# A change to a kernel

A Trainium2 kernel in raw Bass. Each change is traced through the code before it is run; then its result is given, and at the end why.

## The inputs

From the reference program:

~~~python
kernel_name = 'mk_gnn_ffn_d4_gnn_r32_202eb6'
~~~

The reference program's inputs, by name, type and shape:

~~~text
x: float32 [3125, 256]
src: int32 [50000]
dst: int32 [50000]
L0_gnn_W: float32 [256, 256]
L0_gnn_att_src: float32 [4, 64]
L0_gnn_att_dst: float32 [4, 64]
L0_gnn_bias: float32 [256]
L0_ffn_router_w: float32 [8, 256]
L0_ffn_w1: float32 [8, 256, 256]
L0_ffn_b1: float32 [8, 256]
L0_ffn_w2: float32 [8, 256, 256]
L0_ffn_b2: float32 [8, 256]
L1_gnn_W1: float32 [256, 256]
L1_gnn_a1_src: float32 [4, 64]
L1_gnn_a1_dst: float32 [4, 64]
L1_gnn_W2: float32 [256, 256]
L1_gnn_a2_src: float32 [1, 256]
L1_gnn_a2_dst: float32 [1, 256]
L1_ffn_U_i: float32 [256, 256]
L1_ffn_V_i: float32 [256, 256]
L1_ffn_b_i: float32 [256]
L1_ffn_U_f: float32 [256, 256]
L1_ffn_V_f: float32 [256, 256]
L1_ffn_b_f: float32 [256]
L1_ffn_U_c: float32 [256, 256]
L1_ffn_V_c: float32 [256, 256]
L1_ffn_b_c: float32 [256]
L1_ffn_U_o: float32 [256, 256]
L1_ffn_V_o: float32 [256, 256]
L1_ffn_b_o: float32 [256]
L2_gnn_W1: float32 [256, 256]
L2_gnn_b1: float32 [256]
L2_gnn_W2: float32 [256, 256]
L2_gnn_b2: float32 [256]
L2_gnn_W3: float32 [256, 256]
L2_gnn_b3: float32 [256]
L2_ffn_Wr: float32 [256, 8]
L2_ffn_br: float32 [8]
L2_ffn_ln_g: float32 [8, 256]
L2_ffn_ln_b: float32 [8, 256]
L2_ffn_W1: float32 [8, 256, 1024]
L2_ffn_b1: float32 [8, 1024]
L2_ffn_W2: float32 [8, 1024, 256]
L2_ffn_b2: float32 [8, 256]
L3_gnn_W: float32 [256, 256]
L3_ffn_Wg: float32 [256, 8]
L3_ffn_bg: float32 [8]
L3_ffn_W1: float32 [8, 256, 512]
L3_ffn_b1: float32 [8, 512]
L3_ffn_W2: float32 [8, 512, 256]
L3_ffn_b2: float32 [8, 256]
~~~

## The kernel

This version passes the check below. Parts that the changes do not touch are left out, as marked.

~~~python
import concourse.bass as bass
from concourse import mybir
from contextlib import ExitStack, contextmanager
N, E, D = 3125, 50000, 256
P, T = 125, 25
HUGE = 1.0e30
CAP = 3.0e38
TOL = 2.0 ** -18
EPS = 1e-5
W, FOLD, ROWE = 17, 782, 3070
SLOTS = 56
ROWS, LINE, LIST = 4 * W, 32 * 5, 96 * 5
GROUPS = [range(4 * g, min(4 * g + 4, T)) for g in range(7)]
PAIRS = [range(t, min(t + 2, T)) for t in range(0, T, 2)]
# ... lines 15 to 18 left out
class Sig:
    def __init__(self, sem):
        self.sem, self.count, self.base = sem, 0, 0
    def by(self, k=1, times=1):
        self.count += k * times
        return self.sem, k
    def at(self, n):
        return self.sem, self.base + n
    def now(self):
        return self.sem, self.count
class Bodies:
    def __init__(self, block):
        self.block, self.given = block, set()
# ... lines 32 to 42 left out
    def sync(self, fn):
        return self.body("sync", self.block.sync, fn)
# ... lines 45 to 49 left out
class Core:
    def __init__(self, nc, a):
        self.nc, self.a = nc, a
        self.signals, self.spare, self.tensors, self.way = {}, {}, 0, "main"
    def sig(self, name, kind=""):
        key = self.way + kind, name
        if key not in self.signals:
            spare = self.spare.setdefault(self.way + kind, [])
            self.signals[key] = spare.pop() if spare else Sig(self.nc.alloc_semaphore(f"{self.way}{kind}_{name}"))
        s = self.signals[key]
        s.base = s.count
        return s
    def over(self):
        for kind in ("", "_soft", "_token"):
            for key in [x for x in self.signals if x[0] == self.way + kind]:
                self.spare.setdefault(self.way + kind, []).append(self.signals.pop(key))
    def token(self, name):
        return self.sig(name, "_token")
    def softs(self, name, n):
        return [self.sig(f"{name}{i}", "_soft") for i in range(n)]
# ... lines 70 to 77 left out
    def sb(self, ctx, shape, dt=f32):
        self.tensors += 1
        return ctx.enter_context(self.nc.sbuf_tensor(f"sb{self.tensors}", shape, dt))
# ... lines 81 to 84 left out
def two_starts(e, out, src, sig):
    for lo, hi in ((0, 112), (112, P)):
        e.dma_start(out[lo:hi], src[lo:hi]).then_inc(*sig.by(16))
# ... lines 88 to 91 left out
class LayerNorm:
    def __init__(self, k, ctx, src, dst, tag="ln", loaded=None):
        self.loaded = loaded
        self.src, self.dst, self.k = src, dst, k
        self.st, self.mv, self.rs = k.sb(ctx, [P, T, 6]), k.sb(ctx, [P, T, 2]), k.sb(ctx, [P, T, 2])
        self.both, self.apart = k.sb(ctx, [P, T, 2]), k.sb(ctx, [P, T])
        self.stats, self.root, self.normed = k.sig(tag + "_stats"), k.sig(tag + "_root"), k.sig(tag + "_normed")
# ... lines 99 to 128 left out
    def scalar(self, e):
        e.wait_ge(*self.stats.at(5))
        e.activation(self.rs[:, :, 0], self.mv[:, :, 1], ACT.Sqrt, scale=1.0 / D,
                     bias=self.k.epsc[0:P, :]).then_inc(*self.root.by())
    def scalar_rows(self, e):
        e.wait_ge(*self.stats.at(8))
        for t in range(T):
            e.activation(self.dst[:, t, :], self.src[:, t, :], ACT.Identity, scale=self.rs[:, t, 1:2],
                         bias=self.rs[:, t, 0:1]).then_inc(*self.normed.by())
# ... lines 138 to 151 left out
    def __init__(self, k, src, XT, normed=None, banks=8):
        self.k, self.src, self.XT, self.normed, self.banks = k, src, XT, normed, banks
        self.full = k.sig("xt_full")
        self.out = [k.sig("xt_low"), k.sig("xt_high")]
# ... lines 156 to 191 left out
    def __init__(self, k, turned, w, loaded):
        self.k, self.turned, self.w, self.loaded = k, turned, w, loaded
        self.full = k.sig("rows_full")
        self.out = [k.sig("rows_even"), k.sig("rows_odd")]
# ... lines 196 to 202 left out
        for i, ts in enumerate(PAIRS):
# ... lines 204 to 234 left out
        self.over = [k.sb(c, [P, 400]) for _ in range(3)]
# ... lines 236 to 242 left out
        self.part, self.flags = k.sb(c, [128, 1]), k.sb(c, [1, 2])
        self.pad, self.bad, self.full = k.sb(c, [8, 1095]), k.sb(c, [P, 2]), k.sb(c, [1, T])
# ... lines 245 to 248 left out
        self.floats, self.lasts, self.rows_set, self.counted, self.tallied, self.summed, self.placed, self.vs = (
            k.sig(s) for s in ("dst_floats", "lasts_spread", "rows_set", "begins_counted", "edges_tallied",
                               "edges_summed", "begins_placed", "vstep"))
        self.found_in = k.softs("found_in", 5)
    def sync(self, e):
        dst = self.k.a["dst"]
        e.dma_start(self.de[:, :], dst.rearrange("(p c) -> p c", p=P)).then_inc(*self.dst_in.by(16))
        e.dma_start(self.se[:, :], self.k.a["src"].rearrange("(p c) -> p c", p=P)).then_inc(*self.src_in.by(16))
# ... lines 257 to 307 left out
        vs, rec, sf, over = self.vs, self.rec, self.sf, self.over
# ... lines 309 to 345 left out
        vs, over = self.vs, self.over
# ... lines 347 to 396 left out
        self.k, self.odd, self.id16, self.last = k, odd, id16, T - 3 + odd
# ... lines 398 to 506 left out
    def sync(self, e, t):
        m = self.order(t)
        e.wait_ge(*self.neg_made.at(m + 1))
        two_starts(e, self.k.NEG[t], self.mask[:, :], self.neg_out)
        e.wait_ge(*self.cols_out.at(7 * (m + 1)))
        two_starts(e, self.k.ADJ16[t], self.cols[:, :, :].rearrange("p t i -> p (t i)"), self.adj_out)
# ... lines 513 to 515 left out
class InverseRoots:
    def __init__(self, k, ctx):
        self.k, self.tmp = k, k.sb(ctx, [P, T, 3])
        self.vs, self.summed, self.rooted = k.sig("root_step"), k.sig("deg_ready"), k.sig("deg_rooted")
# ... lines 520 to 534 left out
class Heads:
    def __init__(self, k, ctx, turned, WT, WN, AB, H, C, HA, SD):
        self.k, self.turned, self.H, self.C, self.HA, self.SD = k, turned, H, C, HA, SD
        self.inputs = (WT, WN, AB)
# ... lines 539 to 544 stand in the diff
    def sync(self, e):
        for t, ap, s in zip((self.wn[:, :, :], self.ab[:, :, :], self.w[:, :, 0:D]),
                            (self.inputs[1], self.inputs[2], self.inputs[0]),
                            (self.wn_in, self.ab_in, self.w_in)):
            e.dma_start(t, ap.rearrange("(k p) n -> p k n", p=128)).then_inc(*s.by(16))
    def ones(self):
        return self.HA[:, :, 0:self.terms].rearrange("p t (h c) -> p t h c", c=self.C + 1)
    def gpsimd(self, e):
        e.memset(self.ones()[:, :, :, self.C:self.C + 1], 1.0).then_inc(*self.ones_set.by())
# ... lines 554 to 562 left out
    def scalar_first(self, e):
        e.wait_ge(*self.wa_full.at(1))
        src = self.k.PS[:, 7, 0:128].rearrange("p (x n) -> p x n", x=2)[:, :, 0:2 * self.H]
        e.activation(self.w[:, :, D:self.n], src, ACT.Copy).then_inc(*self.wa_out.by())
    def banks(self, i):
        return (6 + 2 * i) % 8
    def tensor(self, e, ahead=None):
        k = self.k
        e.wait_ge(*self.w_in.at(16))
        for i, ts in enumerate(PAIRS):
# ... lines 573 to 583 left out
            m.then_inc(*self.full.by())
# ... lines 585 to 587 left out
        for i, ts in enumerate(PAIRS):
# ... lines 589 to 599 left out
class ToTable:
    def __init__(self, k, heads):
        self.k, self.heads, self.out = k, heads, k.sig("table_out")
    def sync(self, e):
        h = self.heads
        rows = self.k.HR.rearrange("(t p) c -> p t c", p=P)
        for i0, i1 in ((0, 4), (4, 7), (7, 10), (10, 12), (12, 13)):
            t0, t1 = 2 * i0, min(2 * i1, T)
            e.wait_ge(*h.out.at(i1))
            two_starts(e, rows[:, t0:t1, :], h.HA[:, t0:t1, 0:h.terms + h.H], self.out)
# ... lines 610 to 614 left out
        ioP, part = k.sb(ctx, [128, P], bf16), k.sb(ctx, [128, T])
# ... lines 616 to 628 left out
        terms, part9 = k.sb(ctx, [128, W, 9]), k.sb(ctx, [P, 9])
# ... lines 630 to 1063 left out
class CloseFirst:
    def __init__(self, k, ctx, bias):
        self.k, self.bias = k, bias
        self.rec, self.o, self.o2 = (k.sb(ctx, [P, 4, n]) for n in (1, 64, 64))
    def signals(self, k):
        self.vs, self.o_made, self.low_made, self.low_exp = (
            k.sig(s) for s in ("vstep", "o_made", "low_made", "low_exp"))
# ... lines 1071 to 1081 left out
    def scalar(self, e, b):
        e.wait_ge(*self.o_made.at(b + 1))
        e.activation(self.o2[:, :, :], self.o[:, :, :], ACT.Relu, scale=-1.0).then_inc(*self.low_made.by())
        e.wait_ge(*self.low_made.now())
        e.activation(self.o2[:, :, :], self.o2[:, :, :], ACT.Exp, scale=-1.0).then_inc(*self.low_exp.by())
# ... lines 1087 to 1093 left out
class CloseSecond:
    def __init__(self, k, ctx, H1):
        self.H1, self.rec = H1, k.sb(ctx, [P, 4, 1])
    def signals(self, k):
        self.vs = k.sig("vstep")
# ... lines 1099 to 1112 left out
SETS = [range(0, 6), range(6, 12), range(12, 18), range(18, 25)]
class Counts:
    SLOTS = [0, 6, 0, 6]
    def __init__(self, k, ctx):
        self.k, self.flat = k, k.sb(ctx, [P, 13 * N + 1], f16)
        self.ADS = self.flat[:, 0:13 * N].rearrange("p (n c) -> p n c", c=N)
# ... lines 1119 to 1131 stand in the diff
        self.k = k
        flat = H1[:, :, :].rearrange("p t d -> p (t d)")
        self.SR, self.R1 = flat[:, 0:N], flat[:, N:2 * N]
        self.M, self.c1, self.c2, self.s2, self.s8 = (k.sb(ctx, [P, T]) for _ in range(5))
        self.negs = [k.sb(ctx, [P, N], bf16) for _ in range(3)]
    def beside(self, heads, turned):
        self.heads, self.turned = heads, turned
        self.signals()
    def signals(self):
        k = self.k
        self.neg_in, self.neg_used = k.sigs("neg_in", 3), k.sig("neg_used")
        self.source_full, self.source_out = k.sig("source_rows_full"), k.sig("source_rows_out")
        self.vs, self.own_set = k.sig("ahead_step"), k.sig("own_terms_set")
        self.own_full, self.own_out = k.sig("own_rows_full"), k.sig("own_rows_out")
    def sync(self, e, bs):
        for b in bs:
            if b >= 3:
                e.wait_ge(*self.neg_used.at(b - 2))
            two_starts(e, self.negs[b % 3][:, :], self.k.NEG[b], self.neg_in[b % 3])
# ... lines 1151 to 1153 left out
        for g, ts in enumerate(GROUPS):
# ... lines 1155 to 1163 left out
        for g, ts in enumerate(GROUPS):
# ... lines 1165 to 1168 left out
    def scalar_own(self, e):
        heads = self.heads
        e.wait_ge(*heads.out.at(13))
# ... lines 1172 to 1175 left out
        for g, ts in enumerate(GROUPS):
# ... lines 1177 to 1181 left out
        for g, ts in enumerate(GROUPS):
# ... lines 1183 to 1192 left out
    def vector_terms(self, e, x, seen, SD, vs, done):
        lo, hi = SETS[x][0], SETS[x][-1] + 1
# ... lines 1195 to 1203 left out
    def vector(self, e, SD):
# ... lines 1205 to 1207 left out
        e.wait_ge(*self.heads.terms_out.at(1))
        self.vector_terms(e, 0, len(self.FIRST), SD, self.vs, None)
def dense_attention(k, counts, ahead, HA, SD, H1):
    nc = k.nc
    with ExitStack() as ctx:
        ahead.signals()
        R1, c2, s2, s8, held = ahead.R1, ahead.c2, ahead.s2, ahead.s8, len(SETS[0])
# ... lines 1215 to 1219 left out
        ads_in, vs, max_set = k.sigs("ads_in", 2), k.sig("vstep"), k.sig("max_set")
# ... lines 1221 to 1225 left out
        with k.block() as block:
            @block.sync
            def _(e):
                def load_masks(bs):
                    for b in bs:
                        if b >= held + 3:
# ... lines 1232 to 1245 stand in the diff
                    x, ts = halves[q]
                    if q % 2 == 0 and x > 0:
# ... lines 1248 to 1269 left out
            def _(e):
                def read_half(q):
                    x, ts = halves[q]
                    lo, n = 4 * P * (q % 2), len(ts) * P
                    e.wait_ge(*half_full.at(q + 1))
                    e.activation(R2[x % 2][:, lo:lo + n], k.bank(7, n, P), ACT.Copy).then_inc(*half_read.by())
                for u in range(len(units) + 3):
                    if u < len(units):
                        x, j = units[u]
                        lo, n = span(x)
# ... lines 1280 to 1288 left out
                        e.activation(work[u % 7][:, 0:n], R1[:, lo:lo + n], ACT.Relu,
                                     bias=s8[:, j:j + 1]).then_inc(*relued.by())
                    if u >= 3:
                        x, j = units[u - 3]
                        lo, n = span(x)
# ... lines 1294 to 1297 left out
            def _(e):
# ... lines 1299 to 1309 left out
                for u in range(len(units) + 3):
                    if u < len(units):
                        x, j = units[u]
                        lo, n = span(x)
# ... lines 1314 to 1530 left out
    for value, way in ((0, "listed"), (1, "unlisted")):
# ... lines 1532 to 1536 left out
    counts = {s: s.count for spare in k.spare.values() for s in spare}
# ... lines 1538 to 1622 left out
def gat_stage(k, bias, src, WT, WN, AB, H, C, HA, SD, counts=None, ahead=None):
    first = bias is not None
    nc, a = k.nc, k.a
    with ExitStack() as c:
        XT = k.sb(c, [128, 2, N])
        norm = None
        if src is None:
            XN = k.sb(c, [P, T, D])
# ... lines 1631 to 1633 left out
        turned = Transposed(k, src, XT, norm.normed if norm else None)
        heads = Heads(k, c, turned, a[WT], a[WN], a[AB], H, C, HA, SD)
# ... lines 1636 to 1639 left out
        with k.block() as block:
            @block.sync
            def _(e):
                if first:
                    edges.sync(e)
                heads.sync(e)
# ... lines 1646 to 1654 stand in the diff
                        two_starts(e, k.X[:, t:t + 5, :], rows[:, t:t + 5, :], x_in[t // 5])
                    edges.sync_next(e)
                    e.dma_start(bias[:, :], broadcast_row(a["L0_gnn_bias"], P)).then_inc(*bias_in.by(16))
# ... lines 1658 to 1666 left out
            def _(e):
                heads.gpsimd(e)
                if first:
                    edges.gpsimd(e)
                    e.wait_ge(*norm.normed.at(T))
                    e.tensor_tensor(k.X[:, :, :], k.X[:, :, :], src[:, :, :], ALU.add)
            @block.tensor
            def _(e):
# ... lines 1675 to 1687 left out
                if first:
                    e.wait_ge(*heads.out.at(13))
# ... lines 1690 to 1720 left out
def recurrence(k, HS, XN):
    nc = k.nc
    with ExitStack() as ctx:
        XG = k.sb(ctx, [128, L, 6, NC])
        V = k.sb(ctx, [128, 2, 6, 128])
# ... lines 1726 to 1743 left out
    def __init__(self, k, ctx, XG, HS, V):
        self.k, self.XG, self.HS, self.V = k, XG, HS, V
        self.H = [k.sb(ctx, [128, 2, NC + 1]) for _ in range(2)]
        self.C = [k.sb(ctx, [128, 2, NC + 1]) for _ in range(2)]
        self.Cs, self.Gt = k.sb(ctx, [128, 2, NC]), k.sb(ctx, [128, 6, NC])
        self.t1, self.t2, self.t3 = (k.sb(ctx, [128, 2, NC]) for _ in range(3))
        self.df, self.ft, self.go_on = k.sb(ctx, [128, 4]), k.sb(ctx, [1, 2]), k.sb(ctx, [1, 1], i32)
# ... lines 1751 to 1888 left out
        XT = k.sb(c, [128, 2, N])
# ... lines 1890 to 1893 left out
        turned = Transposed(k, XN, XT, norm.normed)
        u_in, v_in, b_in = k.sig("u_in"), k.sig("v_in"), k.sig("b_in")
        full, biased = k.sig("gate_full"), [k.sig("gate_biased_even"), k.sig("gate_biased_odd")]
        items = [(g, m6) for g in range(7) for m6 in range(6)]
# ... lines 1898 to 1950 left out
        ordered, full, added = k.sig("ordered"), k.sig("order_full"), k.sig("order_added")
# ... lines 1952 to 1979 left out
class Convolution:
    RING = 9
    GROUPS = [range(t, min(t + 4, T)) for t in range(0, T, 4)]
    JOINT = [range(0, 2), range(2, 6), range(6, 10), range(10, 13)]
    SLOT = [3, 4] + [i + 5 for i in range(2, 13)]
    def __init__(self, k, ctx, XN, weights, biases, dis, loops, HS=None, room=None):
        self.k, self.weights, self.biases, self.dis, self.loops = k, weights, biases, dis, loops
        self.layers = n = len(weights)
        self.XN, self.HS = XN, HS
        self.hi, self.lo = ([k.sb(ctx, [P, T, D], f16)] for _ in range(2))
# ... lines 1990 to 2002 left out
        self.bias = [k.sb(ctx, [128, D]) for _ in biases]
# ... lines 2004 to 2013 left out
        self.st, self.mv, self.rs = k.sb(ctx, [P, T, 6]), k.sb(ctx, [P, T, 2]), k.sb(ctx, [P, T, 2])
# ... lines 2015 to 2138 left out
        ts = self.GROUPS[g]
# ... lines 2140 to 2233 left out
    def scalar_root(self, e, g):
        t0, t1 = self.tiles(g)
        e.wait_ge(*self.joined.at(5 * g + 4))
        e.activation(self.rs[:, t0:t1, 0], self.mv[:, t0:t1, 1], ACT.Sqrt, scale=1.0 / D,
                     bias=self.k.epsc[0:P, :]).then_inc(*self.rooted.by())
# ... lines 2239 to 2259 left out
        e.activation(y, y, ACT.Relu, bias=self.columns[:, n, h:h + 1]).then_inc(*self.yt_out.by())
    def scalar_rows(self, e, u):
        n, t, r = u // T, u % T, u - T
        e.wait_ge(*self.multiplied.at(r + 1))
        if t == 0:
            e.wait_ge(*self.scale_made.at(n))
        e.activation(self.hi[n % 2][:, t, :], self.k.PS[0:P, 4 + u % 2, 0:D], ACT.Copy,
                     scale=self.there[n % 2][:, t:t + 1]).then_inc(*self.hi_out.by())
# ... lines 2268 to 2347 left out
        firsts, ends = [self.SLOT[g[0]] for g in self.JOINT], [g[-1] + 1 for g in self.JOINT]
# ... lines 2349 to 2423 left out
        ts = self.GROUPS[g]
# ... lines 2425 to 2477 left out
    def run(self):
        with self.k.block() as block:
            block.sync(self.sync)
            block.gpsimd(self.gpsimd)
            block.tensor(self.tensor)
            block.scalar(self.scalar)
            block.vector(self.vector)
class UnlistedConvolution:
    def __init__(self, k, ctx, Y):
        self.k, self.Y = k, Y
        self.XT, self.HS = k.sb(ctx, [128, 2, N]), k.sb(ctx, [P, T, D])
# ... lines 2489 to 2538 left out
def recurrence_and_convolutions(k, XN):
    with ExitStack() as c:
        room = k.sb(c, [128, T * D])
        HS = room[:, 0:2 * N].rearrange("p (s x c) -> p s x c", s=L, x=2)
# ... lines 2543 to 2550 left out
def convolutions(k, XN, HS, room):
# ... lines 2552 to 2556 left out
    def any_order():
        with ExitStack() as c:
            Y = k.sb(c, [P, T, D])
# ... lines 2560 to 2581 left out
def last_convolution(k, XN):
# ... lines 2583 to 2586 left out
    def any_order():
        with ExitStack() as c:
            Y = k.sb(c, [P, T, D])
# ... lines 2590 to 2597 left out
            conv.layer(a["L3_gnn_W"], k.dis1, LayerNorm(k, c, k.X, Y), None, finish)
        normalised(k, XN)
# ... lines 2600 to 2620 stand in the diff
        if c == 0:
            e.wait_ge(*self.got_in[p].at(64))
        for t in self.tiles(p):
            if c > 0:
                e.wait_ge(*self.used[0].at(t + 1))
            e.scalar_tensor_tensor(self.k.X[:, t, :], self.got[c][:, t, :], self.weight[c][:, t:t + 1],
                                   self.k.X[:, t, :], ALU.mult, ALU.add).then_inc(*self.used[c].by())
    def vector_stats(self, e, p):
        ts = self.tiles(p)
# ... lines 2630 to 2644 left out
    def scalar_root(self, e, p):
        t0, t1 = self.tiles(p)[0], self.tiles(p)[-1] + 1
        e.wait_ge(*self.spread.at(p + 1))
        e.activation(self.rs[:, t0:t1, 0], self.mv[:, t0:t1, 1], ACT.Sqrt, scale=1.0 / D,
                     bias=self.k.epsc[0:P, :]).then_inc(*self.rooted.by())
    def vector_root(self, e, p):
        t0, t1 = self.tiles(p)[0], self.tiles(p)[-1] + 1
        e.wait_ge(*self.rooted.at(p + 1))
        e.reciprocal(self.rs[:, t0:t1, 1], self.rs[:, t0:t1, 0]).then_inc(*self.inverse.by())
        e.wait_ge(*self.step.at(4 * p + 4))
# ... lines 2655 to 2667 stand in the diff
            for t in PAIRS[i]:
                m = e.tensor_scalar(self.XN[:, t, :], self.k.X[:, t, :], self.rs[:, t, 1:2], self.rs[:, t, 0:1],
                                    ALU.mult, ALU.add)
            m.then_inc(*self.last_normed.by())
    def turned(self, i):
# ... lines 2673 to 2734 stand in the diff
            if p > 0:
                self.vector_root(e, p - 1)
            self.vector_add(e, p, 1)
            self.vector_stats(e, p)
        self.vector_root(e, 4)
# ... lines 2740 to 2752 stand in the diff
             self.xt_full, self.xt_out, self.last_xt_out) = (
                k.sig(x) for x in ("part_stats", "part_step", "part_spread", "part_rooted", "part_inverse",
# ... lines 2755 to 2763 left out
class Keep:
    def __init__(self, k, ctx, hid, W1, W2, CC, scale, weight=None):
        self.k, self.hid, self.W1, self.W2, self.CC = k, hid, W1, W2, CC
        self.nh, self.width = hid // 128, hid // 128 + (4 if scale else 0)
        self.expert = k.sb(ctx, [128, SLOTS], i32)
        self.source, self.target = k.sb(ctx, [128, SLOTS], i32), k.sb(ctx, [128, SLOTS], i32)
        self.weight = weight or [k.sb(ctx, [P, T]) for _ in range(2)]
        self.L, self.O1, self.O2, self.K = (k.sb(ctx, [P, T, 8]) for _ in range(4))
        self.s1, self.b2s = k.sb(ctx, [P, T, 1]), k.sb(ctx, [128, 8, D])
        self.w1, self.w2 = k.sb(ctx, [128, 8, 2, hid]), k.sb(ctx, [128, 8, self.nh, D])
        self.consts = k.sb(ctx, [128, 8, self.width])
        self.w1_in, self.w2_in, self.con_in, self.b2_in = (
            k.sig(x) for x in ("w1_in", "w2_in", "con_in", "b2_in"))
    def sync(self, e, b2):
        e.dma_start(self.consts[:, :, :], self.CC.rearrange("(e p) w -> p e w", p=128)).then_inc(*self.con_in.by(16))
        e.dma_start(self.b2s[:, :, :].rearrange("p e n -> p (e n)"),
                    broadcast_row(b2.rearrange("e n -> (e n)"), 128)).then_inc(*self.b2_in.by(16))
# ... lines 2781 to 2793 stand in the diff
        return self.w2[:, 4:8, :, :].rearrange("p e k n -> p (e k n)")[:, 0:2 * N].rearrange("p (h n) -> p h n", h=2)
    def signals(self):
        self.ws, self.logits_made, self.logits_exp = (
            self.k.sig(x) for x in ("weight_step", "router_logits", "router_exp"))
# ... lines 2798 to 2834 left out
    def loaded(self, e):
        e.wait_ge(*self.w1_in.at(128))
        e.wait_ge(*self.con_in.at(16))
        e.wait_ge(*self.b2_in.at(16))
class Routing:
    def __init__(self, k, ctx, turned, Wr, bias, keep):
        self.k, self.turned, self.Wr, self.bias, self.keep = k, turned, Wr, bias, keep
        self.wr, self.br = k.sb(ctx, [128, 2, 128]), k.sb(ctx, [P, 8])
        self.K, self.R, self.io, self.s1 = keep.K, k.sb(ctx, [P, T, 8]), k.sb(ctx, [P, 8]), keep.s1
        self.wr_in, self.br_in, self.numbered = k.sig("wr_in"), k.sig("br_in"), k.sig("numbered")
        self.vs, self.full = k.sig("vstep"), k.sig("logits_full")
    def sync(self, e):
        e.dma_start(self.wr[:, :, 0:8], self.Wr.rearrange("(k p) n -> p k n", p=128)).then_inc(*self.wr_in.by(16))
        if self.bias is not None:
            e.dma_start(self.br[:, :], broadcast_row(self.bias, P)).then_inc(*self.br_in.by(16))
# ... lines 2850 to 2852 left out
    def tensor(self, e, g):
# ... lines 2854 to 2861 left out
        m.then_inc(*self.full.by())
# ... lines 2863 to 2875 left out
    def vector(self, e):
# ... lines 2877 to 2879 left out
        e.wait_ge(*self.full.at(7))
# ... lines 2881 to 2886 left out
        self.best(e, L, O1)
        e.wait_ge(*vs.now())
# ... lines 2889 to 2896 stand in the diff
        self.ones = k.sb(ctx, [P, 128], bf16)
        self.run = [k.sb(ctx, [128, T, 8]) for _ in range(2)]
        self.tot = k.sb(ctx, [128, T, 8])
        self.steps, self.order, self.part = k.sb(ctx, [128, T]), k.sb(ctx, [128, SLOTS]), k.sb(ctx, [128, 1])
        self.number, self.spot, self.rest = k.sb(ctx, [P, 2 * T]), k.sb(ctx, [128, 128]), k.sb(ctx, [128, SLOTS])
        self.over, self.nt = k.sb(ctx, [128, 8, T]), k.sb(ctx, [128, 8])
# ... lines 2903 to 2910 left out
        self.hot_set, self.inverted = k.sig("hot_set"), k.sig("inverted")
        self.number_set, self.part_set = k.sig("number_set"), k.sig("part_set")
    def gpsimd(self, e):
# ... lines 2914 to 2923 left out
        iota(e, self.part[:, :], [[0, 1]], up=1).then_inc(*self.tri_set.by())
    def tensor(self, e):
# ... lines 2926 to 2937 left out
        m.then_inc(*self.inverted.by())
    def scalar(self, e):
        e.wait_ge(*self.number_set.at(1))
        e.activation(self.hot_q[:, 0, :, :], self.hot_q[:, 0, :, :], ACT.Copy,
                     scale=self.part[0:P, 0:1]).then_inc(*self.part_set.by())
    def vector(self, e):
        k, vs, keep, te, place, tmp, sf = (self.k, self.vs, self.keep, self.te, self.place, self.tmp, self.sf)
# ... lines 2945 to 2956 left out
        run = self.run[1]
# ... lines 2958 to 2960 left out
        e.tensor_tensor(self.tot[:, :, :], run[:, :, :], all8, ALU.subtract).then_inc(*vs.by())
# ... lines 2962 to 2991 left out
                        ALU.bitwise_and).then_inc(*vs.by())
        e.wait_ge(*vs.now())
# ... lines 2994 to 3009 stand in the diff
                            ALU.is_equal).then_inc(*self.hot_set.by())
        u, second, none = self.u, self.second, self.none
        e.wait_ge(*self.inverted.at(1))
        e.tensor_copy(u[:, :], k.PS[:, 7, SLOTS:2 * SLOTS]).then_inc(*vs.by())
# ... lines 3014 to 3016 left out
        e.scalar_tensor_tensor(u[:, :], k.PS[:, 7, 0:SLOTS], float(T), u[:, :], ALU.mult, ALU.add).then_inc(*vs.by())
# ... lines 3018 to 3025 left out
        e.tensor_tensor(keep.target[:, :], none[:, :], u[:, :], ALU.add).then_inc(*vs.by())
        e.wait_ge(*vs.now())
        e.tensor_scalar(keep.source[:, :], second[:, :], 0.0, None, ALU.max).then_inc(*vs.by())
def experts(k, keep, room, hid, scale, norm, out, joined):
    nc = k.nc
    nh, nb, width = keep.nh, (hid + 511) // 512, keep.width
    with ExitStack() as ctx:
# ... lines 3033 to 3048 left out
        if joined:
            got = None
        elif hid < 1024:
            got = k.sb(ctx, [P, 5, 2, 5, D])
        else:
# ... lines 3054 to 3060 stand in the diff
        stored = k.sig("stored")
        keep.signals()
        best = k.YT[0:2 * N, :].rearrange("(c p t) d -> p c t d", p=P, c=2)
        def hidden(n, c):
            return k.PS[:, 1 + nb * (n % 2) + c // 4, (c % 4) * 128:(c % 4) * 128 + 128]
        with k.block() as block:
# ... lines 3067 to 3076 stand in the diff
                if out is not None:
                    rows = out.rearrange("(t p) d -> p t d", p=P)
                    for n, ts in enumerate(parts):
                        e.wait_ge(*used.at(10 * (n + 1)))
                        two_starts(e, rows[:, ts[0]:ts[-1] + 1, :], k.X[:, ts[0]:ts[-1] + 1, :], stored)
                    e.wait_ge(*stored.now())
            @block.gpsimd
            def _(e):
                for i in range(-3, SLOTS + 2):
                    n = i + 3
                    if n < SLOTS:
                        if n >= 4:
                            e.wait_ge(*row_turned.at(n - 3))
                        e.indirect_dma_start(rows[n % 4][:, :], None, k.XR,
                                             indirect(keep.source[:, n:n + 1])).then_inc(*row_in[n % 4].by(16))
                    n = i - 2
                    if 0 <= n < SLOTS:
                        e.wait_ge(*y_out.at(n + 1))
                        e.indirect_dma_start(k.YT, indirect(keep.target[:, n:n + 1]), ys[n % 4][:, :],
                                             None).then_inc(*y_stored[n % 4].by(16))
# ... lines 3097 to 3134 left out
            def _(e):
                keep.loaded(e)
                value = {}
                for i in range(SLOTS + 2):
# ... lines 3139 to 3165 left out
                    if 0 <= n < SLOTS:
                        v = value.pop(n)
                        e.wait_ge(*down_full.at(n + 1))
                        if n >= 4:
                            e.wait_ge(*y_stored[n % 4].at(16 * (n // 4)))
# ... lines 3171 to 3175 left out
                e.wait_ge(*keep.ws.now())
                for n, ts in enumerate(parts):
                    e.wait_ge(*got_in[n].at(64))
# ... lines 3179 to 3198 left out
def mixture(k, XW, made, hid, W1, Wr, bias, norm, b2, CC, W2, residual, twice,
            out=None, joined=None):
    nc, a = k.nc, k.a
    with ExitStack() as ctx:
        keep = Keep(k, ctx, hid, a[W1], a[W2], a[CC], twice, joined.weight if joined else None)
        with ExitStack() as c:
            XN, XT = XW[0:P, :, :], keep.turned_rows(c)
            first = None if made else LayerNorm(k, c, k.X, XN)
            turned = Transposed(k, XN, XT, first.normed if first else None, banks=6)
            second = LayerNorm(k, c, XN, XN, "ln2") if twice else None
            last = second if second else first
# ... lines 3210 to 3218 stand in the diff
                    routing.sync(e)
                    keep.sync(e, a[b2])
                    if k.listed and hid == 256:
# ... lines 3222 to 3224 left out
                    for t0 in range(0, T, 5):
                        if last:
                            e.wait_ge(*last.normed.at(t0 + 5))
# ... lines 3228 to 3234 stand in the diff
                def _(e):
                    routing.gpsimd(e)
                    placed.gpsimd(e)
                    if residual:
                        e.wait_ge(*first.normed.at(T))
# ... lines 3240 to 3254 left out
                def _(e):
# ... lines 3256 to 3258 left out
                        turned.vector(e, second.vector_stats if second else None)
                    if second:
                        second.vector(e, rows=False, counted=first is None)
                    routing.vector(e)
                    e.wait_ge(*routing.vs.now())
                    placed.vector(e)
        k.over()
        experts(k, keep, XW, hid, twice, norm, out, joined)
        if not joined:
            k.over()
def program(nc, a):
    k = Core(nc, a)
    with ExitStack() as top:
        k.ADJ16 = nc.dram_tensor("adj16", (T, P, N), f16).ap()
        k.NEG = nc.dram_tensor("neg", (T, P, N), bf16).ap()
# ... lines 3274 to 3283 left out
        k.early = [Sig(nc.alloc_semaphore(s)) for s in ("counts_early", "later_counts_early")]
        k.first_out = [Sig(nc.alloc_semaphore(s)) for s in ("first_neg_out", "first_adj_out")]
        k.unlisted = 0
        k.PS = top.enter_context(nc.psum_tensor("ps", [128, 8, 512], f32))
        k.X = k.sb(top, [P, T, D])
        k.ident, k.ones, k.epsc = k.sb(top, [128, 128]), k.sb(top, [128, 128]), k.sb(top, [128, 1])
        k.deg, k.dis0, k.dis1 = (k.sb(top, [P, T]) for _ in range(3))
        k.redo = k.sb(top, [1, 1], i32)
        k.at = k.sb(top, [128, T], i32)
# ... lines 3293 to 3300 left out
        def rest():
# ... lines 3302 to 3305 left out
            with ExitStack() as c0:
                H1 = k.sb(c0, [P, T, D])
                with ExitStack() as c:
# ... lines 3309 to 3318 stand in the diff
                    counts = Counts(k, c)
                    ahead = Ahead(k, c, H1) if k.listed else None
                    gat_stage(k, None, H1, "L1_gnn_W2T", "L1_gnn_W2", "L1_gnn_AB2", 1, 256, HB, SD, counts, ahead)
                    attention_layer_three(k, counts, ahead, HB, SD, H1)
            with ExitStack() as c:
                XN = k.sb(c, [128, T, D])
# ... lines 3325 to 3327 left out
            with ExitStack() as c:
                XN = k.sb(c, [128, T, D])
# ... lines 3330 to 3345 left out
    for name, key in (("L0_gnn_WT", "L0_gnn_W"), ("L1_gnn_W1T", "L1_gnn_W1"), ("L1_gnn_W2T", "L1_gnn_W2"),
                      ("L0_ffn_router_wT", "L0_ffn_router_w")):
# ... lines 3348 to 3376 left out
~~~

## The check

Each version is built for the chip and then run in the instruction-level simulator with its race detector on. The run must end, and the outputs must be finite and agree with the reference within bounds. A version can fail by a data race, a semaphore race, a deadlock, NaN or inf, wrong values, a read of memory that it has not written, or a refusal by the build. The simulator fills memory that was never written with NaN and refuses most reads of bytes that still belong to an earlier tile.

## Change 1, to the kernel above

~~~diff
--- before.py
+++ after.py
@@ -539,6 +539,9 @@
         self.n, self.terms = D + 2 * H, H * (C + 1)
         self.w, self.wn = k.sb(ctx, [128, 2, self.n]), k.sb(ctx, [128, 2, D])
         self.ab = k.sb(ctx, [128, 2, 2 * H])
+        self.signals()
+    def signals(self):
+        k = self.k
         self.w_in, self.wn_in, self.ab_in = k.sig("w_in"), k.sig("wn_in"), k.sig("ab_in")
         self.wa_full, self.wa_out, self.ones_set = k.sig("wa_full"), k.sig("wa_out"), k.sig("ones_set")
         self.full, self.out, self.terms_out = k.sig("rows_full"), k.sig("rows_out"), k.sig("terms_out")
@@ -1119,13 +1122,14 @@
         self.early = k.early
         for s in k.early:
             s.count = 0
-    def load(self, e, x, sig):
+    def load(self, e, x, sig, lo=0, hi=7):
         for n, t in enumerate(SETS[x]):
-            two_starts(e, self.ADS[:, self.SLOTS[x] + n, :], self.k.ADJ16[t], sig)
+            if lo <= n < hi:
+                two_starts(e, self.ADS[:, self.SLOTS[x] + n, :], self.k.ADJ16[t], sig)
     def of(self, x, j):
         return self.ADS[:, self.SLOTS[x]:self.SLOTS[x] + len(SETS[x]), j * P:j * P + P]
-    def sync(self, e, x):
-        self.load(e, x, self.early[x])
+    def sync(self, e, x, lo=0, hi=7):
+        self.load(e, x, self.early[x], lo, hi)
 class Ahead:
     FIRST = SETS[0]
     def __init__(self, k, ctx, H1):
@@ -1232,14 +1236,19 @@
                             e.wait_ge(*ahead.neg_used.at(b - held - 2))
                         two_starts(e, ahead.negs[b % 3][:, :], k.NEG[b], ahead.neg_in[b % 3])
                 load_masks(range(held, held + 3))
-                counts.sync(e, 1)
-                load_masks(range(held + 3, 15))
+                for n in range(3):
+                    counts.sync(e, 1, 2 * n, 2 * n + 2)
+                    load_masks([held + 3 + n])
+                load_masks(range(12, 15))
                 e.wait_ge(*masked.at(T))
-                counts.load(e, 2, ads_in[0])
-                load_masks(range(15, 21))
+                for n in range(3):
+                    counts.load(e, 2, ads_in[0], 2 * n, 2 * n + 2)
+                    load_masks([15 + n])
+                load_masks(range(18, 21))
                 e.wait_ge(*masked.at(2 * T))
-                counts.load(e, 3, ads_in[1])
-                load_masks(range(21, T))
+                for n in range(4):
+                    counts.load(e, 3, ads_in[1], 2 * n, 2 * n + 2)
+                    load_masks([21 + n])
             @block.tensor
             def _(e):
                 def spread_half(q):
@@ -1646,9 +1655,11 @@
                 if ahead:
                     ahead.sync(e, range(0, 3))
                 if counts:
-                    counts.sync(e, 0)
+                    counts.sync(e, 0, 0, 3)
                 if ahead:
                     ahead.sync(e, range(3, len(SETS[0])))
+                if counts:
+                    counts.sync(e, 0, 3)
                 if first:
                     rows = a["x"].rearrange("(t p) d -> p t d", p=P)
                     for t in range(0, T, 5):
@@ -2600,21 +2611,25 @@
     either(k, listed, any_order)
 class JoinedFront:
     PARTS = [range(0, 2), range(2, 5), range(5, 8), range(8, 11), range(11, 13)]
-    def __init__(self, k, ctx, got):
-        self.k, self.ctx, self.got = k, ctx, got
+    def __init__(self, k, ctx, got, WT, WN, AB, SD):
+        self.k, self.got = k, got
         self.weight = [k.sb(ctx, [P, T]) for _ in range(2)]
         self.ys = [k.sb(ctx, [128, D]) for _ in range(4)]
+        self.heads = Heads(k, ctx, None, k.a[WT], k.a[WN], k.a[AB], 4, 64, None, SD)
+    def begin(self, got_in):
+        self.got_in = got_in
+        self.heads.signals()
     def tiles(self, p):
         return range(PAIRS[self.PARTS[p][0]][0], PAIRS[self.PARTS[p][-1]][-1] + 1)
-    def sync(self, e):
+    def sync_ahead(self, e):
         self.heads.sync(e)
-        for s in self.y_stored:
-            e.wait_ge(*s.at(16 * (SLOTS // 4)))
+    def sync_rows(self, e):
         best = self.k.YT[0:2 * N, :].rearrange("(c p t) d -> p c t d", p=P, c=2)
         for p in range(5):
             t0, t1 = self.tiles(p)[0], self.tiles(p)[-1] + 1
             for c in range(2):
                 two_starts(e, self.got[c][:, t0:t1, :], best[:, c, t0:t1, :], self.got_in[p])
+    def sync(self, e):
         self.table.sync(e)
         self.table.sync_end(e)
     def vector_add(self, e, p, c):
@@ -2655,13 +2670,13 @@
         e.wait_ge(*self.inverse.at(2 * p + 1))
         e.scalar_tensor_tensor(self.rs[:, t0:t1, 0], self.mv[:, t0:t1, 0], -1.0, self.rs[:, t0:t1, 1], ALU.mult,
                                ALU.mult).then_inc(*self.inverse.by())
-    def scalar_rows(self, e, p):
+    def scalar_rows(self, e, i):
+        p = [n for n, part in enumerate(self.PARTS) if i in part][0]
         e.wait_ge(*self.inverse.at(2 * p + 2))
-        for i in self.PARTS[p]:
-            for t in PAIRS[i]:
-                m = e.activation(self.XN[:, t, :], self.k.X[:, t, :], ACT.Identity, scale=self.rs[:, t, 1:2],
-                                 bias=self.rs[:, t, 0:1])
-            m.then_inc(*self.normed.by())
+        for t in PAIRS[i]:
+            m = e.activation(self.XN[:, t, :], self.k.X[:, t, :], ACT.Identity, scale=self.rs[:, t, 1:2],
+                             bias=self.rs[:, t, 0:1])
+        m.then_inc(*self.normed.by())
     def vector_rows(self, e, p):
         e.wait_ge(*self.inverse.at(2 * p + 2))
         for i in self.PARTS[p]:
@@ -2673,62 +2688,71 @@
         t0, n = PAIRS[i][0], len(PAIRS[i])
         return (self.XT[:, :, t0 * P:(t0 + n) * P].rearrange("p h (t i) -> p t h i", i=P),
                 self.k.PS[:, i % 2, 0:2 * n * P].rearrange("p (t h i) -> p t h i", h=2, i=P))
+    def tensor_turn(self, e, i):
+        last = self.PARTS[4][0]
+        e.wait_ge(*(self.normed.at(i + 1) if i < last else self.last_normed.at(i - last + 1)))
+        if i >= 2:
+            e.wait_ge(*self.turned_out(i - 2))
+        for n, t in enumerate(PAIRS[i]):
+            for h in range(2):
+                at = (2 * n + h) * P
+                m = e.transpose(self.k.PS[:, i % 2, at:at + P], self.XN[:, t, h * 128:h * 128 + 128],
+                                self.k.ident[0:P, 0:P])
+        m.then_inc(*self.xt_full.by())
+    def turned_out(self, i):
+        last = self.PARTS[4][0]
+        return self.xt_out.at(i + 1) if i < last else self.last_xt_out.at(i - last + 1)
+    def tensor_features(self, e, i):
+        e.wait_ge(*self.turned_out(i))
+        if i >= 3:
+            e.wait_ge(*self.heads.out.at(i - 2))
+        for n, t in enumerate(PAIRS[i]):
+            for h in range(2):
+                m = e.matmul(self.k.PS[0:P, 2 + 2 * (i % 3) + n, 0:self.heads.n], self.XT[:, h, t * P:t * P + P],
+                             self.heads.w[:, h, :], start=h == 0, stop=h == 1)
+        m.then_inc(*self.heads.full.by())
     def tensor(self, e):
-        k, last = self.k, self.PARTS[4][0]
         self.heads.tensor_first(e)
         e.wait_ge(*self.heads.w_in.at(16))
-        for part in self.PARTS:
-            for i in part:
-                e.wait_ge(*(self.normed.at(i + 1) if i < last else self.last_normed.at(i - last + 1)))
-                if i >= 2:
-                    e.wait_ge(*(self.xt_out.at(i - 1) if i - 2 < last else self.last_xt_out.at(i - 1 - last)))
-                for n, t in enumerate(PAIRS[i]):
-                    for h in range(2):
-                        at = (2 * n + h) * P
-                        m = e.transpose(k.PS[:, i % 2, at:at + P], self.XN[:, t, h * 128:h * 128 + 128],
-                                        k.ident[0:P, 0:P])
-                m.then_inc(*self.xt_full.by())
-            for i in part:
-                e.wait_ge(*(self.xt_out.at(i + 1) if i < last else self.last_xt_out.at(i - last + 1)))
-                if i >= 3:
-                    e.wait_ge(*self.heads.out.at(i - 2))
-                for n, t in enumerate(PAIRS[i]):
-                    for h in range(2):
-                        m = e.matmul(k.PS[0:P, 2 + 2 * (i % 3) + n, 0:self.heads.n], self.XT[:, h, t * P:t * P + P],
-                                     self.heads.w[:, h, :], start=h == 0, stop=h == 1)
-                m.then_inc(*self.heads.full.by())
-    def scalar_turned(self, e, p):
-        for i in self.PARTS[p]:
-            e.wait_ge(*self.xt_full.at(i + 1))
-            out, src = self.turned(i)
-            e.activation(out, src, ACT.Copy).then_inc(*self.xt_out.by())
+        self.tensor_turn(e, 0)
+        self.tensor_turn(e, 1)
+        for i in range(13):
+            self.tensor_features(e, i)
+            if i + 2 < 13:
+                self.tensor_turn(e, i + 2)
+    def scalar_turned(self, e, i):
+        e.wait_ge(*self.xt_full.at(i + 1))
+        out, src = self.turned(i)
+        e.activation(out, src, ACT.Copy).then_inc(*self.xt_out.by())
     def vector_turned(self, e, p):
         for i in self.PARTS[p]:
             e.wait_ge(*self.xt_full.at(i + 1))
             out, src = self.turned(i)
             e.tensor_copy(out, src).then_inc(*self.last_xt_out.by())
-    def scalar_features(self, e, p):
-        h = self.heads
-        for i in self.PARTS[p]:
-            ts, b = PAIRS[i], 2 + 2 * (i % 3)
-            e.wait_ge(*h.full.at(i + 1))
-            for x, t in enumerate(ts):
-                e.activation(h.ones()[:, t, :, 0:h.C],
-                             self.k.PS[0:P, b + x, 0:D].rearrange("p (h c) -> p h c", c=h.C), ACT.Copy)
-            e.activation(h.HA[:, ts[0]:ts[-1] + 1, h.terms:h.terms + 2 * h.H],
-                         self.k.PS[0:P, b:b + len(ts), D:h.n], ACT.Copy).then_inc(*h.out.by())
+    def scalar_features(self, e, i):
+        h, ts, b = self.heads, PAIRS[i], 2 + 2 * (i % 3)
+        e.wait_ge(*h.full.at(i + 1))
+        for x, t in enumerate(ts):
+            e.activation(h.ones()[:, t, :, 0:h.C],
+                         self.k.PS[0:P, b + x, 0:D].rearrange("p (h c) -> p h c", c=h.C), ACT.Copy)
+        e.activation(h.HA[:, ts[0]:ts[-1] + 1, h.terms:h.terms + 2 * h.H],
+                     self.k.PS[0:P, b:b + len(ts), D:h.n], ACT.Copy).then_inc(*h.out.by())
     def scalar(self, e):
+        last, firsts = self.PARTS[4][0], [part[0] for part in self.PARTS]
         self.heads.scalar_first(e)
         e.wait_ge(*self.heads.ones_set.at(1))
-        for p in range(4):
-            self.scalar_root(e, p)
-            if p > 0:
-                self.scalar_features(e, p - 1)
-            self.scalar_rows(e, p)
-            self.scalar_turned(e, p)
-        self.scalar_root(e, 4)
-        self.scalar_features(e, 3)
-        self.scalar_features(e, 4)
+        self.scalar_root(e, 0)
+        self.scalar_rows(e, 0)
+        self.scalar_rows(e, 1)
+        for i in range(14):
+            if i + 2 in firsts:
+                self.scalar_root(e, firsts.index(i + 2))
+            if i < last:
+                self.scalar_turned(e, i)
+            if i > 0:
+                self.scalar_features(e, i - 1)
+            if i + 2 < last:
+                self.scalar_rows(e, i + 2)
     def vector(self, e):
         for p in range(5):
             self.vector_add(e, p, 0)
@@ -2740,13 +2764,12 @@
         self.vector_rows(e, 4)
         self.vector_turned(e, 4)
         self.heads.vector(e)
-    def run(self, WT, WN, AB, SD):
-        k, a = self.k, self.k.a
+    def run(self):
+        k = self.k
         with ExitStack() as c:
-            HA, self.XT, self.XN = k.sb(c, [P, T, 268]), k.sb(c, [128, 2, N]), k.sb(c, [P, T, D])
+            self.heads.HA, self.XT, self.XN = k.sb(c, [P, T, 268]), k.sb(c, [128, 2, N]), k.sb(c, [P, T, D])
             self.st, self.mv, self.rs = k.sb(c, [P, T, 6]), k.sb(c, [P, T, 2]), k.sb(c, [P, T, 2])
             self.both, self.apart = k.sb(c, [P, T, 2]), k.sb(c, [P, T])
-            self.heads = Heads(k, c, None, a[WT], a[WN], a[AB], 4, 64, HA, SD)
             self.table = ToTable(k, self.heads)
             self.used = k.sigs("rows_added", 2)
             (self.stats, self.step, self.spread, self.rooted, self.inverse, self.normed, self.last_normed,
@@ -2781,13 +2804,12 @@
         for x in range(8):
             e.dma_start(self.w1[:, x, :, :],
                         self.W1[x].rearrange("(k p) n -> p k n", p=128)).then_inc(*self.w1_in.by(16))
-        self.sync_w2(e, range(4 if self.hid == 1024 else 8))
+        if self.hid < 1024:
+            self.sync_w2(e, range(8))
     def sync_w2(self, e, some):
         for x in some:
             e.dma_start(self.w2[:, x, :, :],
                         self.W2[x].rearrange("(k p) n -> p k n", p=128)).then_inc(*self.w2_in.by(16))
-    def sync_late(self, e):
-        self.sync_w2(e, range(4 if self.hid == 1024 else 8, 8))
     def turned_rows(self, ctx):
         if self.hid < 1024:
             return self.k.sb(ctx, [128, 2, N])
@@ -2889,8 +2911,8 @@
         e.scalar_tensor_tensor(R[:, :, :], O1[:, :, :], -HUGE, L[:, :, :], ALU.mult, ALU.add).then_inc(*vs.by())
         self.best(e, R, O2)
 class Placed:
-    def __init__(self, k, ctx, keep, room, free):
-        self.k, self.keep, self.free = k, keep, free
+    def __init__(self, k, ctx, keep, room):
+        self.k, self.keep = k, keep
         self.hot_r = room[0:P, 2816:6016].bitcast(bf16).rearrange("p (j r) -> p j r", r=128)
         self.hot_q = room[0:P, 0:2800].bitcast(bf16).rearrange("p (f j q) -> p f j q", f=2, q=SLOTS)
         self.sel, self.tri = k.sb(ctx, [P, T, 8], bf16), k.sb(ctx, [P, P], bf16)
@@ -2994,16 +3016,12 @@
         e.tensor_copy(self.qf[:, :], self.qi[:, :])
         e.tensor_copy(self.rf[:, :], self.ri[:, :]).then_inc(*vs.by())
         e.wait_ge(*vs.now())
-        if self.free:
-            e.wait_ge(*self.free[0].at(96))
         e.tensor_tensor(self.hot_q[:, 0, :, :], self.order[0:P, :].unsqueeze(1).broadcast_to([P, 2 * T, SLOTS]),
                         self.qf[:, :].unsqueeze(2).broadcast_to([P, 2 * T, SLOTS]), ALU.is_equal).then_inc(*vs.by())
         e.wait_ge(*vs.now())
         e.tensor_tensor(self.hot_q[:, 1, :, :], self.hot_q[:, 0, :, :],
                         self.number[:, :].unsqueeze(2).broadcast_to([P, 2 * T, SLOTS]),
                         ALU.mult).then_inc(*self.number_set.by())
-        if self.free:
-            e.wait_ge(*self.free[1].at(64))
         for j in range(0, 2 * T, 10):
             e.tensor_tensor(self.hot_r[:, j:j + 10, :], self.spot[0:P, :].unsqueeze(1).broadcast_to([P, 10, 128]),
                             self.rf[:, j:j + 10].unsqueeze(2).broadcast_to([P, 10, 128]),
@@ -3054,7 +3072,7 @@
             got = w1f[0:P, 0:5 * 10 * D].rearrange("p (g c t d) -> p g c t d", g=5, c=2, t=5)
         row_in, y_stored, got_in = k.softs("row_in", 4), k.softs("y_stored", 4), k.sigs("got_in", 5)
         if joined:
-            joined.y_stored, joined.got_in = y_stored, got_in
+            joined.begin(got_in)
         con_set, row_turned, row_out, up_full, h_out, down_full, y_out, used = (
             k.sig(s) for s in ("con_set", "slot_turned", "slot_out", "up_full", "h_out", "down_full", "y_out",
                                "got_used"))
@@ -3067,10 +3085,12 @@
             @block.sync
             def _(e):
                 if joined:
-                    e.nop()
-                    return
+                    joined.sync_ahead(e)
                 for s in y_stored:
                     e.wait_ge(*s.at(16 * (SLOTS // 4)))
+                if joined:
+                    joined.sync_rows(e)
+                    return
                 for n, ts in enumerate(parts):
                     for c in range(2):
                         two_starts(e, got[:, n, c, :, :], best[:, c, ts[0]:ts[-1] + 1, :], got_in[n])
@@ -3210,9 +3230,9 @@
             routing = Routing(k, c, turned, a[Wr], a[bias] if bias else None, keep)
             rows_out = [k.sig("rows_out"), k.sig("late_rows_out")]
             if hid < 1024:
-                placed = Placed(k, c, keep, XT[:, :, :].rearrange("p h n -> p (h n)"), [])
+                placed = Placed(k, c, keep, XT[:, :, :].rearrange("p h n -> p (h n)"))
             else:
-                placed = Placed(k, c, keep, XW[:, :, :].rearrange("p t d -> p (t d)"), rows_out)
+                placed = Placed(k, c, keep, keep.w2[:, 0:4, :, :].rearrange("p e k n -> p (e k n)"))
             with k.block() as block:
                 @block.sync
                 def _(e):
@@ -3228,7 +3248,9 @@
                         two_starts(e, rows[:, t0:t0 + 5, :], XN[:, t0:t0 + 5, :], rows_out[t0 // 15])
                     if hid == 1024:
                         e.wait_ge(*routing.full.at(7))
-                        keep.sync_late(e)
+                        keep.sync_w2(e, range(4, 8))
+                        e.wait_ge(*placed.inverted.at(1))
+                        keep.sync_w2(e, range(0, 4))
                     for s in rows_out:
                         e.wait_ge(*s.now())
                 @block.gpsimd
@@ -3309,10 +3331,10 @@
                     SD = k.sb(c, [P, T, 8])
                     with ExitStack() as c1:
                         XW = k.sb(c1, [128, T, D])
-                        joined = JoinedFront(k, c1, (H1, XW[0:P, :, :]))
+                        joined = JoinedFront(k, c1, (H1, XW[0:P, :, :]), "L1_gnn_W1T", "L1_gnn_W1", "L1_gnn_AB1", SD)
                         mixture(k, XW, False, 256, "L0_ffn_w1", "L0_ffn_router_wT", None, "probs",
                                 "L0_ffn_b2", "L0_ffn_C", "L0_ffn_w2", True, False, None, joined)
-                        joined.run("L1_gnn_W1T", "L1_gnn_W1", "L1_gnn_AB1", SD)
+                        joined.run()
                     attention_layer_two(k, SD, H1)
                 with ExitStack() as c:
                     HB, SD = k.sb(c, [P, T, 259]), k.sb(c, [P, T, 2])
~~~

### Trace

1. Hunks in order.
- `Heads`: nine `k.sig` calls move into `signals()`, still called by `__init__`.
- `Counts.load`/`sync`: `lo`, `hi` windows over ADS slots; same semaphores.
- `dense_attention` sync: loads of ADS sets 1, 2, 3 interleaved with NEG loads.
- `gat_stage`: the set 0 load is split 0..2 and 3..5.
- `JoinedFront`: builds `Heads` in its constructor; adds `begin`, `sync_ahead`, `sync_rows`; tensor and scalar loops run per pair (PSUM banks 0, 1 and 2..7).
- `Keep`: `sync_late` removed; hid 1024 loads no w2 early.
- `Placed`: `free` waits removed; for hid 1024 its room is `keep.w2[:, 0:4]`.
- `experts`: calls `joined.begin(got_in)`; the sync body loads head weights, then rows.
- `mixture`: w2 experts 4..7, then 0..3 after `inverted`.
- `program`: passes head names and SD to the constructor.

2. ADS windows. Set 1 has six tiles: n=0,1,2 gives [0,2), [2,4), [4,6), all covered. Set 3 has seven: the last window [6,8) takes n=6. Masks: held=6, so 6..8, then 9, 10, 11, then 12..14; 15, 16, 17, then 18..20; 21..24. Each appears once, in order. In `gat_stage`, [0,3) and [3,7) cover set 0. Counts on `early[x]` and `ads_in` keep their totals. Does a mask wait now block a count load that the mask's user needs? `load_masks([9])` waits for `neg_used.at(1)`. Its vector consumer is partly left out, so the order there cannot be fully traced; printed lines show no cycle.

3. hid 1024 room. `keep.w2[:, 0:4]` holds 4*8*256 = 8192 floats per partition; Placed reaches 6016. `turned_rows` uses w2[:, 4:8], so the two are disjoint. Sync loads 4..7 after `routing.full.at(7)`, and 0..3 after `placed.inverted.at(1)`, which is put on the last matmul of Placed's tensor body. TensorE matmuls complete in program order, as the Trainium skill's TensorE page says, so hot_q and hot_r have been read. The `free` waits guarded XW against row stores; Placed no longer writes XW, so they go with their reason.

4. JoinedFront pipeline by hand. Tensor: turn 0, turn 1, features 0, turn 2, features 1, and so on. Scalar: root 0, rows 0, rows 1; i=0: root 1 (0+2 is in `firsts`), turned 0, rows 2; i=1: turned 1, features 0, rows 3. Features 0 wait `xt_out` 1, given by turned 0. Turn 2 waits `normed` 3 and `xt_out` 1: both come. Root 1 waits for vector's spread 2; vector at p=1 does root 0 after `rooted` 1, then stats 1: no cycle.
Middle, i=6: root 3, turned 6, features 5, rows 8. Features 6 wait `heads.out` 4, given at i=4.
End: turn 11 waits `last_normed` 1 from vector and `xt_out` 10; features 11 wait `last_xt_out` 1 and `heads.out` 9, given at i=9. Features 12 wait `heads.out` 10, at i=10. It ends.
Banks 2+2*(i%3) are rewritten only after the output of i-3; banks 0, 1 after `turned_out(i-2)`. Bank 7 is read by `scalar_first` before any `xt_out`, and features 2 come after those.

5. Row loads inside `experts`. They overwrite H1 and XW, and XW is the experts' `room`. They follow waits on all four `y_stored` at 16*14, thus every slot's store. Each store follows that slot's y, and through it the matmuls that used the room. `got_in` gets 2*2*16 = 64 per part, matching `got_in[p].at(64)`. No overlap shows.

6. Heads before HA exists: `Heads(k, ctx, None, ..., None, SD)`. The constructor's printed lines touch only `w`, `wn`, `ab`; `run` sets `self.heads.HA` before use. Weights add about 4 KiB per partition in the mixture; the total cannot be formed from the printed lines.

7. Signals and `k.over()`. Does moving nine `k.sig` calls disturb `Keep`'s signals? `over` appends every live Sig to `spare` in dictionary order, and `sig` does `spare.pop()` from the end, then `s.base = s.count`. Keep's `w1_in`, `w2_in`, `con_in`, `b2_in` are taken in `Keep.__init__`; `mixture` calls `k.over()`, then `experts`, where `keep.loaded` still does `wait_ge(*self.w1_in.at(128))`. `at` uses `self.base` at that moment, so these Sigs stay valid only if nothing in `experts` pops them.

8. Stack above Keep's four in the joined mixture (`twice` False): LayerNorm 3, Transposed 3, Routing 5, `late_rows_out` 1, Placed `hot_set`, `inverted`, `number_set`, `part_set` 4 and `tri_set` 1: 17 in print, plus a few in lines 2903 to 2910. `rows_out` no longer adds one: `Heads.__init__` created that key earlier, below Keep's.

9. Pops in `experts` before `keep.loaded`: `got_in` 5; `joined.begin` -> `heads.signals()` 9 (14); `con_set` to `got_used` 8 (22); `stored` 1 (23); `keep.signals` 3 (26). `y_stored` and `row_in` are of the `_soft` kind and use another stack. Before the change it was 17, within the printed 17 plus hidden ones. Now 26 stay above Keep's only if nine or more signals are hidden. Eight hidden Placed lines must also declare `te`, `place`, `tmp`, `sf`, `qi`, `ri`, `qf`, `rf`, `u`, `second`, `none`, so nine more signals look unlikely, though the lines are not seen.

10. Consequence with R signals above Keep's: `b2_in` is pop R+1 and `w1_in` pop R+4. With R=20, `y_out` takes `b2_in`'s Sig, `got_used` `con_in`'s, `stored` `w2_in`'s, `weight_step` `w1_in`'s. `weight_step`'s sig call sets base to the count after w1's 128, so `w1_in.at(128)` asks for 128 more increments, of a signal that vector steps a handful of times. With R=17, `y_out` holds it: at most 56, and y comes after `keep.loaded`. With R=23, `w1_in` survives but `con_in.at(16)` asks for 16 more of `router_logits`. For every R from 17 to 25 the vector body, whose first printed line is `keep.loaded(e)`, waits on increments that cannot come first: a hang.

11. Weighing. Loops, banks, room and counts close. The fault that stands is the recycled Sig whose base moves under `keep.loaded`, brought by `heads.signals()` taking nine signals inside `experts`. It is the same on every schedule, provided fewer than 26 signals lie above Keep's. The forecast is a deadlock in the first mixture's experts block; the hidden signal count is the main doubt.

Verdict before the run: it deadlocks (chance of passing: 36 in 100).

### Result

The version deadlocked.

~~~text
DeadlockException: Deadlock detected!
simulate(): machine quiescent with 5 timeline(s) still parked — deadlock:
  Core 0: PL waits for SP, SP waits for PL.
  The program has branches, so an instruction said to be still to come may never run.
  Core 0: PL is stuck at I-7930 (RegisterMove, just before kernel.py:3110): main_wa_full (Sem126) is 120 and must be >= 121. SP I-13896 (DMACopy, kernel.py:698) would add 16, but comes 65 instructions after I-7892, where SP is stuck; 284 more instructions would add to it.
  Core 0: SP is stuck at I-7892 (EventSemaphore, just before kernel.py:87): main_soft_found_in0 (Sem152) is 80 and must be >= 304. PL I-7939 (DMACopy, kernel.py:3115) would add 16, but comes 5 instructions after I-7930, where PL is stuck; 185 more instructions would add to it.
  Core 0: ACT is stuck at I-11690 (EventSemaphore, just before kernel.py:3215): main_wn_in (Sem124) is 66 and must be >= 67. PL I-82109 (Memset, kernel.py:2937) would add 1, but comes 2924 instructions after I-7930, where PL is stuck; 235 more instructions would add to it.
  Core 0: DVE is stuck at I-9988 (EventSemaphore, just before kernel.py:3163): main_ln_root (Sem118) is 154 and must be >= 282. PL I-61929 (Memset, kernel.py:556) would add 1, but comes 2222 instructions after I-7930, where PL is stuck; 58 more instructions would add to it.
  ... the rest is left out
~~~

## Trying a fix

Step 10 found this: DVE's main_ln_root (Sem118) holds 154 and needs 282, a gap of 128, `w1_in.at(128)`. PL and SP await later slots and stores; the message is cut. The repair keeps Keep's four Sigs out of `spare` until the experts have run.

~~~diff
--- before.py
+++ after.py
@@ -60,7 +60,7 @@
         s.base = s.count
         return s
-    def over(self):
+    def over(self, kept=()):
         for kind in ("", "_soft", "_token"):
-            for key in [x for x in self.signals if x[0] == self.way + kind]:
+            for key in [x for x, s in self.signals.items() if x[0] == self.way + kind and s not in kept]:
                 self.spare.setdefault(self.way + kind, []).append(self.signals.pop(key))
     def token(self, name):
@@ -3285,5 +3285,5 @@
                     e.wait_ge(*routing.vs.now())
                     placed.vector(e)
-        k.over()
+        k.over((keep.w1_in, keep.w2_in, keep.con_in, keep.b2_in))
         experts(k, keep, XW, hid, twice, norm, out, joined)
         if not joined:
~~~

The four weight signals stay live, so no `sig` call in `experts` can pop them or move their bases, whatever the stack depth, and `heads.signals()` keeps its early place. A later `over` should release them. The pool may need up to four more semaphores, and the block hid everything in the run after it, such as the new room for `Placed`. Those risks look smaller than the direct cure. Chance of passing: 85 in 100.

The patched version passed the check.

The run confirms that keeping the four Sigs out of `spare` ends the deadlock. It does not show how many semaphores the pool made, and the patched version was not run on a chip. The patch cures the fault and gives up neither an overlap nor a part of the change. The try's "PL and SP await later slots" does not fit PL: its missing single count is likely `row_turned.at(1)`, the first slot's turn. The release in the joined case rests on left-out lines.

## Why change 1 failed

The rule comes from the code: `at` reads `self.base` when the wait is written, so the old owner of a Sig released by `k.over()` can rely on a new wait on it only until `sig` pops it and resets that base; a wait written earlier keeps its number. Before the change `experts` took 17 Sigs ahead of `keep.loaded`, likely all made after `Keep`'s. A chip would hang too (not run): the wait number is compiled in, and the Trainium skill's page on hangs lists unsatisfiable semaphore waits as a cause.

The trace in hindsight. The forecast was right. Steps 7 to 10 decided it, and they hold: the pop order, 26 takes against 17, and the moved base.

Step 9 rested on the left-out `Placed` lines for the number of hidden signals. The missing 128 settles that doubt: `w1_in` itself was taken, so the pops reached the fourth Sig below the top group. If the left-out lines of `experts` take none, at most 22 Sigs lay above `Keep`'s, hence at most five beyond the 17 in print. Which new name took it is not shown.

Step 2's doubt about the left-out mask consumer is not what stopped the run, and the patched version passed with those loads interleaved. Step 6's space total and step 3's new room for `Placed` also passed in that version.

To carry over. When a change makes more signals inside a phase whose allocator recycles by last in, first out, count the pops against the signals created after any object that outlives the phase, and check whether its waits read a base that a new owner resets.
